# A change to a kernel

A Trainium2 kernel in Tile for eight cores. Each change is traced through the code before it is run; then its result is given, and at the end why.

## The reference

~~~python
import numpy as np
import jax
import jax.numpy as jnp
def _softmax(x, axis=-1):
    return jax.nn.softmax(x, axis=axis)
def _gelu(x):
    return jax.nn.gelu(x, approximate=True)
def _silu(x):
    return jax.nn.silu(x)
def _sigmoid(x):
    return jax.nn.sigmoid(x)
def _layernorm(x, axis=-1, eps=1e-05):
    m = jnp.mean(x, axis=axis, keepdims=True)
    v = jnp.var(x, axis=axis, keepdims=True)
    return (x - m) / jnp.sqrt(v + eps)
def _scatter_add(tgt, idx, src, axis=0):
    return tgt.at[idx].add(src)
def _segment_sum(src, seg, n):
    return jax.ops.segment_sum(src, seg, n)
kernel_name = 'mk_adaln_d1_jaxref_r8_0b6c38'
def setup_float32(seed: int=0):
    np.random.seed(seed)
    _w = jnp.asarray
    def _L0_attn_setup():
        import jax, jax.numpy as jnp
        import numpy as np
        import math
        D_MODEL = 256
        N_HEADS = 16
        D_HEAD = 128
        BATCH = 2
        SEQ = 256
        key = jax.random.key(0)
        ks = jax.random.split(key, 5)
        std = 0.02
        x = jax.random.normal(ks[0], (BATCH, SEQ, D_MODEL), dtype=jnp.float32)
        W_Q = std * jax.random.normal(ks[1], (N_HEADS, D_HEAD, D_MODEL), dtype=jnp.float32)
        W_K = std * jax.random.normal(ks[2], (N_HEADS, D_HEAD, D_MODEL), dtype=jnp.float32)
        W_V = std * jax.random.normal(ks[3], (N_HEADS, D_HEAD, D_MODEL), dtype=jnp.float32)
        W_O = std * jax.random.normal(ks[4], (N_HEADS, D_MODEL, D_HEAD), dtype=jnp.float32)
        return {'x': x, 'W_Q': W_Q, 'W_K': W_K, 'W_V': W_V, 'W_O': W_O}
    _L0_attn_in = _L0_attn_setup()
    def _L0_ffn_setup():
        import jax, jax.numpy as jnp
        import numpy as np
        B, S, D = (4, 256, 256)
        E = 8
        N_SHARE = 2
        N_ROUTED = E - N_SHARE
        H = 1024 // E
        key = jax.random.key(0)
        ks = jax.random.split(key, 12)
        s = 0.02
        return {'x': jax.random.normal(ks[0], (B, S, D), jnp.float32), 'Wg': jax.random.normal(ks[1], (D, E), jnp.float32) * s, 'bg': jnp.zeros((E,), jnp.float32), 'Wgate': jax.random.normal(ks[2], (N_ROUTED, D, H), jnp.float32) * s, 'bgate': jnp.zeros((N_ROUTED, H), jnp.float32), 'Wup': jax.random.normal(ks[3], (N_ROUTED, D, H), jnp.float32) * s, 'bup': jnp.zeros((N_ROUTED, H), jnp.float32), 'Wdown': jax.random.normal(ks[4], (N_ROUTED, H, D), jnp.float32) * s, 'bdown': jnp.zeros((N_ROUTED, D), jnp.float32), 'Ws_up': jax.random.normal(ks[5], (D, N_SHARE * H), jnp.float32) * s, 'bs_up': jnp.zeros((N_SHARE * H,), jnp.float32), 'Ws_down': jax.random.normal(ks[6], (N_SHARE * H, D), jnp.float32) * s, 'bs_down': jnp.zeros((D,), jnp.float32)}
    _L0_ffn_in = _L0_ffn_setup()
    _L0_c = _w((lambda *s: np.random.randn(*s).astype(np.float32) * 0.05)(8, 256))
    _L0_wmod = _w((lambda *s: np.random.randn(*s).astype(np.float32) * 0.05)(256, 6 * 256) * 256 ** (-0.5))
    _d = {'L0_attn_x': _L0_attn_in['x'], 'L0_attn_W_Q': _L0_attn_in['W_Q'], 'L0_attn_W_K': _L0_attn_in['W_K'], 'L0_attn_W_V': _L0_attn_in['W_V'], 'L0_attn_W_O': _L0_attn_in['W_O'], 'L0_ffn_Wg': _L0_ffn_in['Wg'], 'L0_ffn_bg': _L0_ffn_in['bg'], 'L0_ffn_Wgate': _L0_ffn_in['Wgate'], 'L0_ffn_bgate': _L0_ffn_in['bgate'], 'L0_ffn_Wup': _L0_ffn_in['Wup'], 'L0_ffn_bup': _L0_ffn_in['bup'], 'L0_ffn_Wdown': _L0_ffn_in['Wdown'], 'L0_ffn_bdown': _L0_ffn_in['bdown'], 'L0_ffn_Ws_up': _L0_ffn_in['Ws_up'], 'L0_ffn_bs_up': _L0_ffn_in['bs_up'], 'L0_ffn_Ws_down': _L0_ffn_in['Ws_down'], 'L0_ffn_bs_down': _L0_ffn_in['bs_down'], 'L0_c': _L0_c, 'L0_wmod': _L0_wmod}
    _x0 = _d['L0_attn_x']
    _d['L0_attn_x'] = jax.random.normal(jax.random.fold_in(jax.random.key(0), 1), (8, 512, 256), dtype=_x0.dtype)
    del _x0
    return _d
def reference_float32(L0_attn_x, L0_attn_W_Q, L0_attn_W_K, L0_attn_W_V, L0_attn_W_O, L0_ffn_Wg, L0_ffn_bg, L0_ffn_Wgate, L0_ffn_bgate, L0_ffn_Wup, L0_ffn_bup, L0_ffn_Wdown, L0_ffn_bdown, L0_ffn_Ws_up, L0_ffn_bs_up, L0_ffn_Ws_down, L0_ffn_bs_down, L0_c, L0_wmod):
    def _L0_attn_ref(x, W_Q, W_K, W_V, W_O):
        import jax, jax.numpy as jnp
        import numpy as np
        import math
        D_MODEL = 256
        N_HEADS = 16
        D_HEAD = 128
        BATCH = 2
        SEQ = 256
        d_head = W_Q.shape[1]
        seq_len = x.shape[1]
        scale = 1.0 / math.sqrt(d_head)
        q = jnp.einsum('bsd,hed->bhse', x, W_Q)
        k = jnp.einsum('bsd,hed->bhse', x, W_K)
        v = jnp.einsum('bsd,hed->bhse', x, W_V)
        scores = jnp.einsum('bhse,bhme->bhsm', q, k) * scale
        causal = jnp.triu(jnp.ones((seq_len, seq_len), dtype=bool), k=1)
        scores = jnp.where(causal, jnp.float32(-1000000000.0), scores)
        pattern = jax.nn.softmax(scores, axis=-1)
        z = jnp.einsum('bhsm,bhme->bhse', pattern, v)
        out = jnp.einsum('bhse,hde->bsd', z, W_O)
        return out
    def _L0_ffn_ref(x, Wg, bg, Wgate, bgate, Wup, bup, Wdown, bdown, Ws_up, bs_up, Ws_down, bs_down):
        import jax, jax.numpy as jnp
        import numpy as np
        B, S, D = (4, 256, 256)
        E = 8
        N_SHARE = 2
        N_ROUTED = E - N_SHARE
        H = 1024 // E
        b, s, d = x.shape
        T = b * s
        n = Wgate.shape[0]
        xf = x.reshape(T, d)
        gate = xf @ Wg + bg
        vals, ids = jax.lax.top_k(gate, n)
        rows = jnp.arange(T)[:, None]
        masked = jnp.full_like(gate, -jnp.inf).at[rows, ids].set(vals)
        probs = jax.nn.softmax(masked, axis=-1)
        routed_mask = (ids[:, :, None] == jnp.arange(n)).any(axis=1)
        w = probs[:, :n] * routed_mask
        g = jnp.einsum('td,ndh->tnh', xf, Wgate) + bgate
        u = jnp.einsum('td,ndh->tnh', xf, Wup) + bup
        h = jax.nn.silu(g) * u
        eo = jnp.einsum('tnh,nhd->tnd', h, Wdown) + bdown
        routed_out = jnp.einsum('tnd,tn->td', eo, w)
        share = jax.nn.silu(xf @ Ws_up + bs_up) @ Ws_down + bs_down
        return (routed_out + share).reshape(b, s, d)
    x = L0_attn_x
    mod = (_silu(L0_c) @ L0_wmod).reshape(L0_c.shape[0], 6, 1, -1)
    sa, ca, ga, sb, cb, gb = (mod[:, 0], mod[:, 1], mod[:, 2], mod[:, 3], mod[:, 4], mod[:, 5])
    ga = (2 * (ga >= 0) - 1) * jnp.maximum(jnp.abs(ga), 0.25)
    gb = (2 * (gb >= 0) - 1) * jnp.maximum(jnp.abs(gb), 0.25)
    h = _layernorm(x, axis=-1) * (1 + ca) + sa
    x = x + ga * _L0_attn_ref(h, L0_attn_W_Q, L0_attn_W_K, L0_attn_W_V, L0_attn_W_O)
    h = _layernorm(x, axis=-1) * (1 + cb) + sb
    x = x + gb * _L0_ffn_ref(h, L0_ffn_Wg, L0_ffn_bg, L0_ffn_Wgate, L0_ffn_bgate, L0_ffn_Wup, L0_ffn_bup, L0_ffn_Wdown, L0_ffn_bdown, L0_ffn_Ws_up, L0_ffn_bs_up, L0_ffn_Ws_down, L0_ffn_bs_down)
    return x
_drawn_inputs = setup_float32
def setup_float32(seed=0):
    import zlib
    import numpy as np
    out = dict(_drawn_inputs(seed))
    spreads = {'L0_ffn_bg': (0.0, 0.8),
     'L0_ffn_bgate': (0.0, 0.8),
     'L0_ffn_bup': (0.0, 0.8),
     'L0_ffn_bdown': (0.0, 0.8),
     'L0_ffn_bs_up': (0.0, 0.8),
     'L0_ffn_bs_down': (0.0, 1.076)}
    factors = {'L0_attn_W_Q': 8.0,
     'L0_attn_W_K': 8.0,
     'L0_attn_W_V': 6.8,
     'L0_attn_W_O': 6.717,
     'L0_ffn_Wg': 8.0,
     'L0_ffn_Wgate': 8.0,
     'L0_ffn_Wup': 8.0,
     'L0_ffn_Wdown': 8.0,
     'L0_ffn_Ws_up': 4.298,
     'L0_ffn_Ws_down': 4.051}
    for name, (base, spread) in spreads.items():
        noise = np.random.default_rng([zlib.crc32(name.encode()), seed]).standard_normal(out[name].shape)
        drawn = base * np.exp(spread * noise) if base else spread * noise
        out[name] = jnp.asarray(drawn.astype(out[name].dtype))
    for name, factor in factors.items():
        out[name] = (out[name] * factor).astype(out[name].dtype)
    return out
def setup_inputs():
    return {k: jnp.asarray(v).astype(jnp.bfloat16) for k, v in setup_float32(0).items()}
def reference(**inputs):
    out = reference_float32(**{k: v.astype(jnp.float32) for k, v in inputs.items()})
    return jax.tree.map(lambda v: v.astype(jnp.bfloat16), out)
~~~

## The kernel

This version passes the check below.

~~~python
import math
import concourse.bass as bass
import concourse.tile as tile
from concourse import mybir
from concourse.libnrt import ArmIdentity, get_dma_mask_from_physical
F32 = mybir.dt.float32
BF = mybir.dt.bfloat16
ACT = mybir.ActivationFunctionType
ALU = mybir.AluOpType
AX = mybir.AxisListType
POOL = mybir.EngineType.Pool
NH, DH, D, S = 16, 128, 256, 512
NT = 4
TS = ((0, 1, 2), (3,))
NE, H = 6, 128
ZD = 10
SCALE = 1.0 / math.sqrt(DH)
EPS = 1e-5
def input_shard_spec():
    b = ("core_a", "core_b", "hbm")
    return {"L0_attn_x": (b, None, None), "L0_c": (b, None)}
def kernel(tc: tile.TileContext, ins: dict, outs: list) -> None:
    nc = tc.nc
    out = outs[0]
    x = ins["L0_attn_x"]
    with (
        tc.sbuf_pool(name="const", bufs=1) as cst,
        tc.sbuf_pool(name="work", bufs=3) as wk,
        tc.psum_pool(name="ps", bufs=8) as ps,
    ):
        xs = cst.tile([128, NT, D], BF, name="xs")
        rtb = cst.tile([128, 14], BF, name="rtb")
        wmod = cst.tile([128, 2, 6 * D], BF, name="wmod")
        WT = cst.tile([128, 3, 2, NH, 128], BF, name="WT")
        WoT = cst.tile([128, NH, D], BF, name="WoT")
        wg = cst.tile([128, 2, 8], BF, name="wg")
        bg = cst.tile([128, 8], BF, name="bg")
        wga = cst.tile([128, 2, NE, H], BF, name="wga")
        wup = cst.tile([128, 2, NE, H], BF, name="wup")
        wsu = cst.tile([128, 2, 2 * H], BF, name="wsu")
        wdn = cst.tile([128, NE + 2, D], BF, name="wdn")
        bdn = cst.tile([128, D], BF, name="bdn")
        xr = x[0].rearrange("(t p) d -> p t d", p=128)
        cT = cst.tile([128, 2], BF, name="cT")
        nc.sync.dma_start(out=xs[:, 0:2, :], in_=xr[:, 0:2, :])
        nc.scalar.dma_start(out=xs[:, 2:4, :], in_=xr[:, 2:4, :])
        nc.sync.dma_start(out=cT[:], in_=ins["L0_c"][0].rearrange("(k p) -> p k", p=128))
        wmr = ins["L0_wmod"].rearrange("(k p) n -> p k n", p=128)
        def load_t(name, a, b):
            w = ins["L0_attn_" + name][a:b].rearrange("h r c -> (h r) c")
            if name == "W_O":
                dst = WoT[:, a:b, :].rearrange("p h d -> p (h d)")[:, None, :]
            else:
                dst = WT[:, ("W_Q", "W_K", "W_V").index(name), :, a:b, :].rearrange("p k h e -> p k (h e)")
            nc.sync.dma_start_transpose(out=dst, in_=w)
        nc.sync.dma_start(out=wmod[:, :, 0:2 * D], in_=wmr[:, :, 0:2 * D])
        for a, b in ((0, 2), (2, 4)):
            for name in ("W_Q", "W_K", "W_V"):
                load_t(name, a, b)
        nc.sync.dma_start(out=wmod[:, :, 2 * D:], in_=wmr[:, :, 2 * D:])
        for a, b in ((4, 8), (8, 16)):
            for name in ("W_Q", "W_K", "W_V"):
                load_t(name, a, b)
        load_t("W_O", 0, 8)
        def load_ffn(i):
            if i == 0:
                nc.sync.dma_start(out=rtb[:, 0:6], in_=ins["L0_ffn_bgate"].rearrange("n p -> p n"))
                nc.sync.dma_start(out=rtb[:, 6:12], in_=ins["L0_ffn_bup"].rearrange("n p -> p n"))
                nc.sync.dma_start(out=rtb[:, 12:14], in_=ins["L0_ffn_bs_up"].rearrange("(n p) -> p n", p=128))
                nc.sync.dma_start(out=bdn[0:6, :], in_=ins["L0_ffn_bdown"][:, :])
                nc.sync.dma_start(out=bdn[6:7, :], in_=ins["L0_ffn_bs_down"][None, :])
            elif i == 1:
                nc.sync.dma_start(out=wdn[:, 0:NE], in_=ins["L0_ffn_Wdown"].rearrange("n p d -> p n d"))
                nc.sync.dma_start(out=wdn[:, NE:], in_=ins["L0_ffn_Ws_down"].rearrange("(n p) d -> p n d", p=128))
            elif i == 2:
                nc.sync.dma_start(out=wg[:], in_=ins["L0_ffn_Wg"].rearrange("(k p) n -> p k n", p=128))
                nc.sync.dma_start(out=bg[0:1, :], in_=ins["L0_ffn_bg"][None, :])
                nc.sync.dma_start(out=wsu[:], in_=ins["L0_ffn_Ws_up"].rearrange("(k p) n -> p k n", p=128))
            else:
                k = i - 3
                for w, name in ((wga, "L0_ffn_Wgate"), (wup, "L0_ffn_Wup")):
                    nc.sync.dma_start(out=w[:, k], in_=ins[name].rearrange("n (k p) h -> k p n h", p=128)[k])
        ident = cst.tile([128, 128], BF, name="ident")
        nc.gpsimd.memset(ident[:], 1.0)
        nc.gpsimd.affine_select(ident[:], ident[:], [[1, 128]], ALU.is_equal, 0.0, base=0, channel_multiplier=-1)
        mhalf = cst.tile([128, NT], F32, name="mhalf")
        nc.gpsimd.memset(mhalf[:], -0.5)
        nc.gpsimd.memset(bdn[:], 0.0)
        nc.gpsimd.memset(bg[:], 0.0)
        ones = cst.tile([128, 128], BF, name="ones")
        nc.vector.memset(ones[:], 1.0)
        shift = cst.tile([128, 1], F32, name="shift")
        nc.vector.memset(shift[:], -18.0)
        V = cst.tile([128, NT, NH, 130], BF, name="V")
        sel = cst.tile([128, NE, 128], BF, name="sel")
        def ln_stats(src, tiles, name, side=lambda i: None):
            n = len(tiles)
            st = wk.tile([128, n, 6], F32, name="st" + name, tag="st")
            mv = wk.tile([128, n, 2], F32, name="mv" + name, tag="mv")
            rs = wk.tile([128, n], F32, name="rs" + name, tag="rs")
            for i, t in enumerate(tiles):
                nc.vector.bn_stats(st[:, i, :], src[:, t, :])
                side(i)
            for i in range(n):
                nc.vector.bn_aggr(mv[:, i, :], st[:, i, :])
            side(n)
            nc.vector.tensor_scalar(rs[:], mv[:, :, 1], EPS, None, ALU.add)
            nc.gpsimd.tensor_tensor(rs[:], rs[:], mhalf[:, 0:n], ALU.pow)
            return mv, rs
        def ln_apply(src, tiles, dst_bf, stats):
            mv, rs = stats
            for i, t in enumerate(tiles):
                nc.vector.tensor_scalar(dst_bf[:, i, :], src[:, t, :], mv[:, i, 0:1], rs[:, i:i + 1],
                                        ALU.subtract, ALU.mult)
        sc_e = cst.tile([128, 2], F32, name="sc_e")
        sc_r = cst.tile([128, 2], F32, name="sc_r")
        sc_f = cst.tile([128, 2], F32, name="sc_f")
        scT = cst.tile([128, 2, 3], BF, name="scT")
        mod = cst.tile([128, 12], F32, name="mod")
        gcol = cst.tile([128, 4], BF, name="gcol")
        grow = cst.tile([1, 2 * D], BF, name="grow")
        gab = cst.tile([128, 2 * D], BF, name="gab")
        gate = gab[:].rearrange("q (p a) -> q a p", a=4)
        rt = cst.tile([128, 14], F32, name="rt")
        def silu_c(i):
            if i == 0:
                nc.vector.tensor_scalar(sc_e[:], sc_e[:], 1.0, None, ALU.add)
            elif i == 1:
                nc.vector.reciprocal(sc_r[:], sc_e[:])
            elif i == 2:
                nc.vector.tensor_tensor(scT[:, :, 0], cT[:], sc_r[:], ALU.mult)
        def mod_h():
            m_ps = ps.tile([128, 4], F32, name="m_psh", tag="b")
            for j in range(4):
                for k in range(2):
                    nc.tensor.matmul(m_ps[:, j:j + 1], wmod[:, k, j * 128:(j + 1) * 128], scT[:, k, 0:1],
                                     start=(k == 0), stop=(k == 1 and j < 2))
                if j >= 2:
                    nc.tensor.matmul(m_ps[:, j:j + 1], ones[0:1, :], ones[0:1, 0:1], start=False, stop=True)
            nc.vector.tensor_copy(mod[:, 0:4], m_ps[:])
        def silu_split():
            nc.vector.tensor_tensor(sc_f[:], cT[:], sc_r[:], ALU.mult)
            for i in range(3):
                if i:
                    nc.vector.tensor_copy(scT[:, :, i], sc_f[:])
                if i < 2:
                    nc.vector.tensor_tensor(sc_f[:], sc_f[:], scT[:, :, i], ALU.subtract)
        def mod_rest():
            m_ps = ps.tile([128, 8, 3], F32, name="m_psr", tag="b")
            for j in range(4, 12):
                for k in range(2):
                    c = (j if j < 6 else j + 4 if j < 8 else j - 2) * 128
                    w = wmod[:, k, c:c + 128]
                    nc.tensor.matmul(m_ps[:, j - 4, :], w, scT[:, k, :], start=(k == 0), stop=(k == 1))
            nc.vector.tensor_reduce(mod[:, 4:12], m_ps[:], AX.X, ALU.add)
            sg = cst.tile([128, 4], F32, name="gsign")
            m = mod[:, 4:8]
            nc.vector.tensor_scalar(sg[:], m, 0.0, 2.0, ALU.is_ge, ALU.mult)
            nc.vector.tensor_scalar(sg[:], sg[:], -1.0, None, ALU.add)
            nc.vector.tensor_tensor(m, m, sg[:], ALU.mult)
            nc.vector.tensor_scalar(m, m, 0.25, None, ALU.max)
            nc.vector.tensor_tensor(m, m, sg[:], ALU.mult)
            nc.vector.tensor_copy(gcol[:], m)
            nc.vector.tensor_scalar(mod[:, 10:12], mod[:, 10:12], 1.0, None, ALU.add)
        def gate_row(i):
            if i == 0:
                nc.gpsimd.dma_start(out=grow[:], in_=gcol[:])
            else:
                nc.gpsimd.dma_start(out=gab[:], in_=grow[:, None, :].broadcast_to([1, 128, 2 * D]))
        def bias_cols():
            nc.vector.tensor_copy(rt[:], rtb[:])
        hn = cst.tile([128, NT, D], BF, name="hn")
        hT = cst.tile([128, 2, S], BF, name="hT")
        wdg = wdn
        bdg = bdn
        tp1 = {}
        def LN1_t(hf):
            for k in range(2):
                tp = tp1[(hf, k)] = ps.tile([128, 256], BF, name=f"tp{k}{hf}", tag="b")
                for i in range(2):
                    nc.tensor.transpose(tp[:, i * 128:(i + 1) * 128], hn[:, hf * 2 + i, k * 128:(k + 1) * 128],
                                        ident[:])
        def LN1_e(hf):
            c = slice(hf * 256, hf * 256 + 256)
            nc.scalar.activation(hT[:, 0, c], tp1[(hf, 0)][:], ACT.Identity, bias=mod[:, 0:1], scale=mod[:, 2:3])
            nc.vector.tensor_scalar(hT[:, 1, c], tp1[(hf, 1)][:], mod[:, 3:4], mod[:, 1:2], ALU.mult, ALU.add)
        QT = cst.tile([128, NH, S], BF, name="QT")
        KT = cst.tile([128, NH, S], BF, name="KT")
        zT = cst.tile([128, NH, S], BF, name="zT")
        def weights_o(h):
            w = WoT[:, h:h + 2, :].rearrange("e h (a p) -> e h a p", a=2)
            nc.gpsimd.tensor_tensor(w, w, gate[:, None, 0:2, :].broadcast_to([128, 2, 2, 128]), ALU.mult)
        pps = {}
        def proj_pe(h, cs):
            for m in range(2):
                if (h, m) not in pps:
                    pps[(h, m)] = ps.tile([128, S], F32, name=f"qk{h}_{m}", tag="b")
                for k in range(2):
                    nc.tensor.matmul(pps[(h, m)][:, cs], WT[:, m, k, h, :], hT[:, k, cs], start=(k == 0), stop=(k == 1))
        def proj_act(h):
            for m, dst in ((0, QT), (1, KT)):
                nc.scalar.activation(dst[:, h, :], pps.pop((h, m))[:], ACT.Copy)
        def proj(h):
            proj_pe(h, slice(0, S))
            proj_act(h)
        def projv(h):
            for t2 in range(2):
                projv_t(h, t2)
        def projv_t(h, t2):
            p_ps = ps.tile([128, 2, 2, 128], F32, name=f"v{h}_{t2}", tag="b")
            for i in range(2):
                t = t2 * 2 + i
                for k in range(2):
                    nc.tensor.matmul(p_ps[:, i], hT[:, k, t * 128:(t + 1) * 128], WT[:, 2, k, h:h + 2, :],
                                     start=(k == 0), stop=(k == 1))
            nc.vector.tensor_copy(V[:, t2 * 2:t2 * 2 + 2, h:h + 2, 0:128], p_ps[:])
        rls = cst.tile([128, NH, NT], F32, name="rls")
        pts = {}
        zs = {}
        def scores(h, half):
            q0, q1 = TS[half][0] * 128, TS[half][-1] * 128 + 128
            for bi, kts in enumerate(((0,), (1, 2)) if half == 0 else ((0, 1, 2, 3),)):
                n = sum(q1 - max(q0, kt * 128) for kt in kts)
                s_ps = ps.tile([128, n], F32, name=f"s{h}_{half}_{bi}", tag="b")
                P = wk.tile([128, n], BF, name=f"p{h}_{half}_{bi}", tag=f"P{n}_{bi}", bufs=4)
                off, dg = 0, []
                for kt in kts:
                    lo = max(q0, kt * 128)
                    w = q1 - lo
                    nc.tensor.matmul(s_ps[:, off:off + w], KT[:, h, kt * 128:(kt + 1) * 128], QT[:, h, lo:lo + w],
                                     start=True, stop=True)
                    for t in range(lo // 128, q1 // 128):
                        pts[(h, kt, t)] = P[:, off + t * 128 - lo:off + t * 128 - lo + 128]
                    if lo == kt * 128:
                        dg.append(off // 128)
                    off += w
                nc.scalar.activation(P[:], s_ps[:], ACT.Exp, bias=shift[:], scale=SCALE)
                d = P[:].rearrange("p (a b) -> p a b", b=128)[:, dg[0]:dg[-1] + 1:max(1, dg[-1] - dg[0]), :]
                nc.gpsimd.affine_select(d, d, [[0, len(dg)], [1, 128]], ALU.is_ge, 0.0, base=0, channel_multiplier=-1)
        def group(h, half):
            if half == 0:
                return [(h, t) for t in TS[0]], rls[:, h, 0:3], zT[:, h, 0:384]
            return [(h, 3), (h + 1, 3)], rls[:, h:h + 2, 3], zT[:, h:h + 2, 384:512]
        pvs = {}
        def pv(h, half):
            pv_pe(h, half)
            pv_dve(h, half)
        def pv_pe(h, half=1):
            items = group(h, half)[0]
            z_ps = pvs[(h, half)] = ps.tile([128, len(items), 130], F32, name=f"z{h}_{half}", tag="b")
            for i, (g, t) in enumerate(items):
                for kt in range(t + 1):
                    nc.tensor.matmul(z_ps[:, i, 0:129], pts.pop((g, kt, t)), V[:, kt, g, 0:129], start=(kt == 0),
                                     stop=(kt == t))
        def pv_dve(h, half=1):
            items, rl, _ = group(h, half)
            n, z_ps = len(items), pvs.pop((h, half))
            nc.vector.reciprocal(rl, z_ps[:, :, 128])
            z = wk.tile([128, n, 128], BF, name=f"zz{h}_{half}", tag=f"zz{half}", bufs=6)
            nc.vector.tensor_tensor(z[:], z_ps[:, :, 0:128], rl[:, :, None].broadcast_to([128, n, 128]), ALU.mult)
            if half == 0:
                nc.sync.dma_start_transpose(out=zT[:, h, 0:384].rearrange("p (a b) -> p a b", b=128),
                                            in_=z[:].rearrange("p a b -> p (a b)"))
            elif h < ZD:
                nc.sync.dma_start_transpose(out=zT[:, h:h + 2, 384:512], in_=z[:].rearrange("p a b -> p (a b)"))
            else:
                zs[(h, half)] = z
        def ztrans(h):
            if h < ZD:
                return
            items, _, dst = group(h, 1)
            t_ps = ps.tile([128, 2, 128], BF, name=f"zt{h}", tag="b")
            z = zs.pop((h, 1))
            for i in range(2):
                nc.tensor.transpose(t_ps[:, i, :], z[:, i, :], ident[:])
            nc.vector.tensor_copy(dst, t_ps[:])
        acc = {}
        def wout(h, half):
            if h == 0:
                for t in TS[half][0::2]:
                    n = min(2, TS[half][-1] + 1 - t)
                    a = ps.tile([128, n, D], F32, name=f"o{t}", tag="b")
                    for i in range(n):
                        acc[t + i] = a[:, i, :], i == 0
            for t in TS[half]:
                a, first = acc[t]
                nc.tensor.matmul(a, zT[:, h, t * 128:(t + 1) * 128], WoT[:, h, :],
                                 start=(h == 0 and first), stop=(h == NH - 1), skip_group_check=True)
            if h == NH - 1:
                for t in TS[half]:
                    nc.vector.tensor_tensor(x2[:, t, :], acc[t][0], xs[:, t, :], ALU.add)
        x2 = cst.tile([128, NT, D], F32, name="x2")
        TN = [len(t) for t in TS]
        ws = [cst.tile([128, TN[i], 8], BF, name=f"w{i}") for i in range(2)]
        for i in range(2):
            nc.vector.memset(ws[i][:], 1.0)
        h2T_ = [cst.tile([128, 2, TN[i] * 128], BF, name=f"h2T{i}") for i in range(2)]
        hid_ = [cst.tile([128, NE + 2, TN[i] * 128], BF, name=f"hid{i}") for i in range(2)]
        wT_ = [cst.tile([128, TN[i] * 128], BF, name=f"wT{i}") for i in range(2)]
        st2 = {}
        rtr = {}
        def ln2_stats(half, side=lambda i: None):
            st2[half] = ln_stats(x2, TS[half], f"2{half}", side)
        def ln2_norm(half):
            hn2 = wk.tile([128, TN[half], D], BF, name=f"hn2_{half}", tag=f"hn2{half}", bufs=1)
            ln_apply(x2, TS[half], hn2, st2[half])
            st2[half] = hn2
        def ln2_a(half):
            ln2_stats(half)
            ln2_norm(half)
        def ln2_b(half):
            hn2, h2T = st2[half], h2T_[half]
            tps = []
            for k in range(2):
                tp = ps.tile([128, TN[half] * 128], BF, name=f"tp2{half}_{k}", tag="b")
                tps.append(tp)
                for i in range(TN[half]):
                    nc.tensor.transpose(tp[:, i * 128:(i + 1) * 128], hn2[:, i, k * 128:(k + 1) * 128], ident[:])
            nc.scalar.activation(h2T[:, 0, :], tps[0][:], ACT.Identity, bias=mod[:, 8:9], scale=mod[:, 10:11])
            nc.vector.tensor_scalar(h2T[:, 1, :], tps[1][:], mod[:, 11:12], mod[:, 9:10], ALU.mult, ALU.add)
        def router_a(half):
            h2T, n = h2T_[half], TN[half]
            gt_ps = ps.tile([128, n, 8], F32, name=f"gt{half}", tag="b")
            for i in range(n):
                for k in range(2):
                    nc.tensor.matmul(gt_ps[:, i, :], h2T[:, k, i * 128:(i + 1) * 128], wg[:, k, :],
                                     start=(k == 0), stop=False)
                nc.tensor.matmul(gt_ps[:, i, :], ones[:], bg[:], start=False, stop=True)
            gl = wk.tile([128, n, 8], F32, name=f"gl{half}", tag=f"gl{half}", bufs=1)
            srt = wk.tile([128, n, 8], F32, name=f"srt{half}", tag=f"srt{half}", bufs=1)
            msk = wk.tile([128, n, 8], F32, name=f"msk{half}", tag=f"msk{half}", bufs=1)
            sm = wk.tile([128, n], F32, name=f"sm{half}", tag=f"sm{half}", bufs=1)
            for i in range(n):
                nc.vector.max(srt[:, i, :], gt_ps[:, i, :])
            nc.vector.tensor_tensor(gl[:], gt_ps[:], srt[:, :, 0:1].broadcast_to([128, n, 8]), ALU.subtract)
            nc.scalar.activation(gl[:], gl[:], ACT.Tanh, scale=0.5)
            nc.vector.tensor_tensor(msk[:], gt_ps[:], srt[:, :, 5:6].broadcast_to([128, n, 8]), ALU.is_ge)
            rtr[half] = gl, msk, sm
        def router_c(half, side=lambda: None):
            gl, msk, sm = rtr[half]
            nc.vector.scalar_tensor_tensor(msk[:], gl[:], 1.0, msk[:], ALU.add, ALU.mult)
            nc.vector.tensor_scalar(gl[:], gl[:], -1.0, 1.0, ALU.mult, ALU.add)
            side()
            nc.vector.reciprocal(gl[:], gl[:])
        def router_d(half):
            for i in range(3):
                router_e(half, i)
        def router_e(half, i):
            gl, msk, sm = rtr[half]
            if i == 0:
                nc.vector.tensor_tensor(gl[:], msk[:], gl[:], ALU.mult)
            if i == 1:
                nc.vector.tensor_reduce(sm[:], gl[:], AX.X, ALU.add)
            if i < 2:
                return
            nc.vector.reciprocal(sm[:], sm[:])
            nc.vector.tensor_tensor(ws[half][:, :, 0:6], gl[:, :, 0:6],
                                    sm[:, :, None].broadcast_to([128, TN[half], 6]), ALU.mult)
        def router_b(half):
            w_ps = ps.tile([8, TN[half] * 128], BF, name=f"wps{half}", tag="b")
            for i in range(TN[half]):
                nc.tensor.transpose(w_ps[:, i * 128:(i + 1) * 128], ws[half][:, i, :], ident[:])
            nc.scalar.activation(wT_[half][0:8, :], w_ps[:], ACT.Copy)
            if half == 0:
                for n in range(NE):
                    (nc.sync if n < NB else nc.gpsimd).dma_start(out=wB[:, n, :], in_=wT_[0][n:n + 1, None, :].broadcast_to([1, 128, 384]))
        y = hn
        NB = 4
        wB = cst.tile([128, NE, 384], BF, name="wB")
        gus = {}
        def gu_pe(half, n, js=(0, 1)):
            h2T, N = h2T_[half], TN[half] * 128
            if (half, n) not in gus:
                if half == 0:
                    gu = [ps.tile([128, N], F32, name=f"gu{half}_{n}_{j}", tag="b")[:] for j in range(2)]
                else:
                    t = ps.tile([128, 2, N], F32, name=f"gu{half}_{n}", tag="b")
                    gu = [t[:, 0], t[:, 1]]
                gus[(half, n)] = [gu, None]
            for j in js:
                for k in range(2):
                    w = (wga, wup)[j][:, k, n, :] if n < NE else wsu[:, k, j * 128:(j + 1) * 128]
                    nc.tensor.matmul(gus[(half, n)][0][j], w, h2T[:, k, :], start=(k == 0), stop=(k == 1))
        def gu_act(half, n):
            hid, e = hid_[half], gus[(half, n)]
            if n < NE:
                if e[1] is None:
                    e[1] = wk.tile([128, TN[half] * 128], BF, name=f"sg{half}_{n}", tag=f"sg{half}" if (half, n) not in ((0, 4), (0, 5)) else f"sgx{n}", bufs=4 if (half, n) not in ((0, 4), (0, 5)) else 1)
                nc.scalar.activation(e[1][:], e[0][0], ACT.Silu, bias=rt[:, n:n + 1])
            else:
                for j in range(2):
                    nc.scalar.activation(hid[:, NE + j, :], e[0][j], ACT.Silu, bias=rt[:, 12 + j:13 + j])
        def gu_mm(half, n):
            gu_pe(half, n)
            gu_act(half, n)
        def gu_dve(half, n):
            if n < NE:
                gu, sg = gus.pop((half, n))
                nc.vector.scalar_tensor_tensor(hid_[half][:, n, :], gu[1], rt[:, 6 + n:7 + n], sg[:], ALU.add, ALU.mult)
        def ffn_gu(half, n):
            gu_mm(half, n)
            gu_dve(half, n)
        def ffn_w(half, n):
            if half == 0:
                h = hid_[0][:, n, :]
                (nc.gpsimd if n < 2 else nc.vector).tensor_tensor(h, h, wB[:, n, :], ALU.mult)
                return
            wb = ps.tile([128, 3, 128], F32, name=f"wb{half}_{n}", tag="b")
            for j in range(3):
                nc.tensor.matmul(wb[:, j], sel[:, n + j, :], wT_[half][:], start=True, stop=True)
            wbs = wk.tile([128, 3, 128], BF, name=f"wbs{half}_{n}", tag="wbs", bufs=3)
            nc.scalar.activation(wbs[:], wb[:], ACT.Copy)
            h = hid_[1][:, n:n + 3, :]
            nc.vector.tensor_tensor(h, h, wbs[:], ALU.mult)
        def ffn_down(half, i, mid=None, at=0):
            hid, wT, t = hid_[half], wT_[half], TS[half][i]
            y_ps = ps.tile([128, D], F32, name=f"y{half}_{i}", tag="b")
            for k, n in enumerate(((0, NE, NE + 1, 4, 5, 2, 1, 3), (NE, NE + 1, 0, 1, 2, 3, 4, 5))[half]):
                nc.tensor.matmul(y_ps[:], hid[:, n, i * 128:(i + 1) * 128], wdg[:, n, :], start=(k == 0), stop=False)
                if mid and k == at:
                    mid()
            nc.tensor.matmul(y_ps[:], wT[:, i * 128:(i + 1) * 128], bdg[:], start=False, stop=True)
            nc.vector.tensor_tensor(y[:, t, :], y_ps[:], x2[:, t, :], ALU.add)
        def own(t):
            nc.scalar.dma_start(out=out[0, t * 128:(t + 1) * 128], in_=y[:, t, :])
        def last_tile(p, what):
            if "s" in what:
                scores(2 * p, 1)
                scores(2 * p + 1, 1)
            if "v" in what:
                pv(2 * p - 2, 1)
            if "z" in what and p >= 2:
                ztrans(2 * p - 4)
            for g in (2 * p - 10, 2 * p - 9) if "o" in what else ():
                wout(g, 1)
        def row_check():
            ok = wk.tile([128, 2, NH * NT], BF, name="ok", tag="ok", bufs=1)
            r = rls[:].rearrange("p a b -> p (a b)")
            nc.gpsimd.tensor_scalar(ok[:, 0], r, 1e-22, None, ALU.is_ge)
            nc.gpsimd.tensor_scalar(ok[:, 1], r, 1e22, None, ALU.is_le)
            return ok
        def row_sum(ok):
            n = wk.tile([128, 1], BF, name="okn", tag="okn", bufs=1)
            with nc.allow_low_precision("an exact integer count, at most 128 a partition"):
                nc.vector.tensor_reduce(n[:], ok[:].rearrange("p a b -> p (a b)"), AX.X, ALU.add)
            return n
        def row_total(n):
            c_ps = ps.tile([1, 1], F32, name="c_ps", tag="b")
            flag = cst.tile([1, 1], mybir.dt.int32, name="flag")
            nc.tensor.matmul(c_ps[:], ones[:, 0:1], n[:], start=True, stop=True)
            nc.vector.tensor_copy(flag[:], c_ps[:])
            return flag
        def safe_attention():
            nc.vector.tensor_copy(x2[:], xs[:])
            fs = ps.tile([128, S], F32, name="fs", tag="b")
            ft = ps.tile([128, S], BF, name="ft", tag="b")
            with tc.For_i(0, NH) as h:
                hs = bass.ds(h, 1)
                for t in range(NT):
                    n = (t + 1) * 128
                    s_ps, t_ps, z_ps, o_ps = fs[:, 0:n], ft[:, 0:n], fs[:, 0:128], fs[:, 128:128 + D]
                    nc.tensor.matmul(s_ps, QT[:, hs, t * 128:n], KT[:, hs, 0:n], start=True, stop=True)
                    sm = wk.tile([128, S], F32, name=f"fsm{t}", tag="fsm", bufs=2)
                    nc.scalar.activation(sm[:, 0:n], s_ps, ACT.Copy, scale=SCALE)
                    nc.gpsimd.affine_select(sm[:, n - 128:n], sm[:, n - 128:n], [[-1, 128]], ALU.is_ge, -1e9, base=0,
                                            channel_multiplier=1)
                    mx = wk.tile([128, 2], F32, name=f"fmx{t}", tag="fmx", bufs=1)
                    nc.vector.tensor_reduce(mx[:, 0:1], sm[:, 0:n], AX.X, ALU.max)
                    nc.vector.tensor_scalar(sm[:, 0:n], sm[:, 0:n], mx[:, 0:1], None, ALU.subtract)
                    nc.scalar.activation(sm[:, 0:n], sm[:, 0:n], ACT.Exp, accum_out=mx[:, 1:2])
                    nc.vector.reciprocal(mx[:, 1:2], mx[:, 1:2])
                    P = wk.tile([128, S], BF, name=f"fp{t}", tag="P512_0", bufs=4)
                    nc.vector.tensor_scalar(P[:, 0:n], sm[:, 0:n], mx[:, 1:2], None, ALU.mult)
                    for kt in range(t + 1):
                        nc.tensor.transpose(t_ps[:, kt * 128:(kt + 1) * 128], P[:, kt * 128:(kt + 1) * 128], ident[:])
                    PT = wk.tile([128, S], BF, name=f"fpt{t}", tag="P512_0", bufs=4)
                    nc.vector.tensor_copy(PT[:, 0:n], t_ps)
                    for kt in range(t + 1):
                        nc.tensor.matmul(z_ps, V[:, kt, hs, 0:128], PT[:, kt * 128:(kt + 1) * 128],
                                         start=(kt == 0), stop=(kt == t))
                    nc.vector.tensor_copy(zT[:, hs, t * 128:n], z_ps)
                    nc.tensor.matmul(o_ps, zT[:, hs, t * 128:n], WoT[:, hs, :], start=True, stop=True)
                    nc.vector.tensor_tensor(x2[:, t, :], x2[:, t, :], o_ps, ALU.add)
        def redo():
            safe_attention()
            for half in range(2):
                ln2_a(half)
                ln2_b(half)
                if half == 0:
                    router_a(0)
                    router_c(0)
                    router_d(0)
                    router_b(0)
                    for n in range(6):
                        gu_pe(0, n)
                        if n < 4:
                            gu_act(0, n)
                        if n < 3:
                            gu_dve(0, n)
        def prep_ffn(n):
            w = (wdn[:, n] if n < NE + 2 else bdn[:]).rearrange("h (a p) -> h a p", a=2)
            nc.gpsimd.tensor_tensor(w, w, gate[:, 2:4, :], ALU.mult)
        gath = cst.tile([128, 7, NT, D], BF, name="gath")
        def warm(name, n, cols=256):
            d_ps = ps.tile([128, cols], F32, name="warm" + name, tag="b")
            for i in range(n):
                nc.tensor.matmul(d_ps[:].rearrange("p (a b) -> p a b", b=128), ones[:],
                                 ones[:, None, :].broadcast_to([128, cols // 128, 128]), start=True, stop=True)
        def at(f, h, *a):
            if 0 <= h < NH:
                f(h, *a)
        nc.gpsimd.memset(V[:, :, 0:2, 128:130], 1.0)
        ALL = {mybir.EngineType.PE, POOL, mybir.EngineType.SP, mybir.EngineType.DVE, mybir.EngineType.Activation}
        with tc.manual_schedule(engines=ALL):
            nc.scalar.activation(sc_e[:], cT[:], ACT.Exp, scale=-1.0)
            sta = ln_stats(xs, (0, 1), "1a", lambda i: silu_c(i - 2))
            silu_c(1)
            stb = ln_stats(xs, (2, 3), "1b", lambda i: silu_c(i + 2))
            warm("a", 18)
            mod_h()
            ln_apply(xs, (0, 1), hn, sta)
            warm("b", 3)
            LN1_t(0)
            ln_apply(xs, (2, 3), hn[:, 2:4, :], stb)
            LN1_e(0)
            warm("c", 1)
            LN1_t(1)
            LN1_e(1)
            proj_pe(0, slice(0, 256))
            projv_t(0, 0)
            nc.gpsimd.memset(V[:, :, 2:NH, 128:130], 1.0)
            silu_split()
        with tc.manual_schedule(engines={mybir.EngineType.PE, POOL, mybir.EngineType.SP}):
            proj_pe(0, slice(256, S))
            proj_act(0)
            projv_t(0, 1)
            proj(1)
            wos = {5: 0, 7: 2, 8: 4, 9: 6, 10: 8, 11: 10, 12: 12, 13: 14}
            wouts = {h: (h - 6,) for h in range(6, 10)} | {10: (4, 5), 11: (6, 7), 12: (8, 9)}
            wouts |= {12: (8,), 13: (9,), 14: (10, 11), 15: (12,)} | {17: (13,), 18: (14,), 19: (15,)}
            for h in range(NH + 4):
                at(scores, h, 0)
                if h % 2 == 1:
                    at(projv, h + 1)
                if h < NH - 1:
                    at(pv, h - 1, 0)
                at(proj, h + 2)
                for g in wouts.get(h, ()) if h != NH - 1 else ():
                    wout(g, 0)
                if h in wos:
                    weights_o(wos[h])
                if h == 1:
                    mod_rest()
                if 2 <= h < 4:
                    gate_row(h - 2)
                if h == 4:
                    load_t("W_O", 8, 16)
                if 5 <= h < 10:
                    load_ffn(h - 5)
                if h == 1:
                    nc.gpsimd.memset(sel[:], 1.0)
                if h == 3 or h == 4:
                    for w in wT_[h - 3:h - 2]:
                        nc.gpsimd.memset(w[:], 0.0)
                if h == 2:
                    nc.gpsimd.affine_select(sel[:], sel[:], [[1, NE], [0, 128]], ALU.is_equal, 0.0, base=0,
                                            channel_multiplier=-1)
                if h >= NH - 1:
                    last_tile(h - NH + 1, "s")
                if h == NH - 1:
                    pv(h - 1, 0)
                    for g in wouts[h]:
                        wout(g, 0)
                if h == NH:
                    pv(NH - 1, 0)
                if h >= NH:
                    last_tile(h - NH + 1, "v" if h == NH else "vz")
                if 9 <= h < 15:
                    prep_ffn(h - 9)
                elif h >= 17:
                    prep_ffn(h - 11)
        with tc.manual_schedule(engines=ALL):
            last_tile(5, "s")
            ln2_stats(0)
            last_tile(5, "vzo")
            last_tile(6, "svzo")
            bias_cols()
            last_tile(7, "s")
            ln2_norm(0)
            last_tile(7, "vzo")
            wout(6, 1)
            pv_pe(14)
            wout(7, 1)
            pv_dve(14)
            ln2_b(0)
            nc.scalar.activation(sc_e[:], h2T_[0][:, 0, 0:2], ACT.Silu)
            ok = row_check()
            for g in range(8, 12):
                wout(g, 1)
            last_tile(8, "z")
            last_tile(9, "z")
            router_a(0)
            gu_pe(0, 0, (0,))
            gu_act(0, 0)
            def rest():
                for g in range(12, 16):
                    wout(g, 1)
                gu_pe(0, 0, (1,))
            oks = row_sum(ok)
            router_c(0, rest)
            ln2_stats(1, lambda i: router_e(0, i))
            router_e(0, 2)
            nc.gpsimd.memset(gath[:, :, 0, 0], 0.0)
            gu_mm(0, 1)
            ln2_norm(1)
            gu_dve(0, 0)
            gu_mm(0, 2)
            flag = row_total(oks)
            router_b(0)
            gu_mm(0, 3)
            gu_dve(0, 1)
            ln2_b(1)
            gu_dve(0, 2)
            gu_mm(0, 4)
            gu_dve(0, 3)
            gu_mm(0, 5)
        total = nc.values_load(flag[0:1, 0:1], min_val=0, max_val=256 * NH * NT,
                               skip_runtime_bounds_check_because="two tests of 128 * NH * NT rows")
        with tc.If(total != 256 * NH * NT, preferred_fallthrough_block=False):
            redo()
        with tc.manual_schedule(engines={mybir.EngineType.PE, POOL, mybir.EngineType.DVE, mybir.EngineType.Activation}):
            gu_pe(1, 0)
            router_a(1)
            gu_act(1, 0)
            ffn_w(0, 0)
            gu_dve(0, 4)
            gu_mm(0, 6)
            ffn_w(0, 1)
            gu_dve(0, 5)
            ffn_w(0, 4)
            ffn_w(0, 5)
            ffn_w(0, 2)
            gu_mm(1, 1)
            ffn_w(0, 3)
            gu_mm(1, 2)
            gu_mm(1, 3)
            router_c(1, lambda: gu_dve(1, 0))
            gu_mm(1, 4)
            ffn_down(0, 0)
            router_e(1, 0)
            gu_dve(1, 1)
            router_e(1, 1)
            gu_dve(1, 2)
            router_e(1, 2)
            gu_dve(1, 3)
            gu_dve(1, 4)
            ffn_gu(1, 5)
            ffn_gu(1, 6)
            ffn_down(0, 1, lambda: router_b(1), 7)
            own(0)
            def w1():
                ffn_w(1, 0)
                ffn_w(1, 3)
            ffn_down(0, 2, w1, 2)
            own(1)
            own(2)
            ffn_down(1, 0)
            own(3)
        arms = [ArmIdentity(k, n=128) for k in range(128)]
        by_logical = {a.logical: a.pa for a in arms}
        pieces = [(0, 1), (1, 2), (2, 3), (3, 4)]
        with tc.collective(replica_groups=[list(range(8))], shared_outs=[gath[:]], sems=len(pieces)) as cc:
            for arm in tc.SwitchCoreId([POOL, mybir.EngineType.SP], n=128):
                r = arm.logical % 8
                base = arm.logical - r
                dst = by_logical[base]
                for (t0, t1), recv in zip(pieces, cc.sems):
                    if r == 0:
                        inc = sum(bin(get_dma_mask_from_physical(by_logical[base + k].phys, dst.phys)).count("1")
                                  for k in range(1, 8))
                        cc.wait_entry_barrier(synchronizes=[gath[:, :, t0:t1, :]])
                        cc.wait_inc(recv, inc, acquire=[gath[:, :, t0:t1, :]])
                        for t in range(t0, t1):
                            nc.sync.dma_start(out=out[1:8, t * 128:(t + 1) * 128].rearrange("r p d -> p r d"),
                                              in_=gath[:, :, t, :])
                    else:
                        cc.remote_dma(gath[:, r - 1, t0:t1, :], y[:, t0:t1, :], remote_sem=recv, pid=dst.pnc,
                                      routing_id=dst.rid,
                                      dma_engine_mask=get_dma_mask_from_physical(arm.pa.phys, dst.phys))
~~~

## The check

Each version is built for the chip and then run in the instruction-level simulator with its race detector on. The run must end, and the outputs must be finite and agree with the reference within bounds. A version can fail by a data race, a semaphore race, a deadlock, NaN or inf, wrong values, a read of memory that it has not written, or a refusal by the build. The simulator fills memory that was never written with NaN and refuses most reads of bytes that still belong to an earlier tile. Tile gives a tile its slot at its first write; tiles of one tag take their slots in the order in which the code first writes them, while other ready work may be reordered; a deadlock over slots is found when the kernel is built.

## Change 1, to the kernel above

~~~diff
--- before.py
+++ after.py
@@ -589,8 +589,8 @@
             ln2_norm(0)
             last_tile(7, "vzo")
             wout(6, 1)
+            wout(7, 1)
             pv_pe(14)
-            wout(7, 1)
             pv_dve(14)
             ln2_b(0)
             nc.scalar.activation(sc_e[:], h2T_[0][:, 0, 0:2], ACT.Silu)
@@ -656,7 +656,8 @@
             gu_dve(1, 4)
             ffn_gu(1, 5)
             ffn_gu(1, 6)
-            ffn_down(0, 1, lambda: router_b(1), 7)
+            ffn_down(0, 1)
+            router_b(1)
             own(0)
             def w1():
                 ffn_w(1, 0)
~~~

### Trace

1. The diff has two hunks.
   - Hunk 1, third scheduled block: `wout(7, 1)` moves ahead of `pv_pe(14)`. It touches the PSUM accumulator of tile 3 (`acc[3]`), `zT[:, 7, 384:512]`, `WoT[:, 7, :]`, and the slot order of tag "b".
   - Hunk 2, last scheduled block: `ffn_down(0, 1, lambda: router_b(1), 7)` becomes `ffn_down(0, 1)` followed by `router_b(1)`. It touches the tag "b" tiles `y0_1` and `wps1`, plus `wT_[1]`, `y` and `x2`.

2. Hunk 1, data. `wout(7, 1)` runs for t=3 only: `nc.tensor.matmul(a, zT[:, h, t * 128:(t + 1) * 128], WoT[:, h, :], start=(h == 0 and first), ...)`. With h=7, start is False and stop is False. Who writes `zT[:, 7, 384:512]`? `group(6, 1)` covers heads 6 and 7. Since 6 < ZD=10, `pv_dve(6)` issues a DMA transpose into `zT[:, 6:8, 384:512]`. `last_tile(p, "v")` calls `pv(2p-2, 1)`, so head 6 comes at p=4, that is h=19 of the loop. That stands before the third block, so the writer precedes the read in code order, and Tile supplies the wait.

3. Is head 7 accumulated once and in a sane place? `last_tile(5,"o")` gives heads 0 and 1, `last_tile(6)` 2 and 3, `last_tile(7)` 4 and 5; then come wout 6 and 7, then 8 to 11, then 12 to 15. Each head appears once. Addition order over heads is unchanged, because `pv_pe(14)` writes a different tile, `z14_1`.

4. Hunk 1, slots. `wout(7, 1)` makes no tile, since `a` is created only at h == 0. `pv_pe(14)` allocates `z14_1`. The first-write order in tag "b" is unaltered: z14_1, then tp2 tiles. Could the PE queue now block on something that depends on `pv_pe(14)`? `wout(7,1)` needs the DMA transpose of z6_1, whose inputs were produced at p=4, and WoT weights scaled by `weights_o(6)` on Pool at h=9. Neither depends on `pv_pe(14)`. No cycle arises there.

5. Hunk 2, old order. In tile half 0, i=1, the loop over k runs 0..7; at k=7, after the matmul with n=3, `mid()` ran `router_b(1)`. After it came the closing matmul `wT[:, i * 128:...]` and bdg, then the add into `y[:, 1, :]`. The new order runs the closing matmul and add first, then router_b. The closing matmul reads `wT_[0]`, as half is 0, so it does not need router_b(1).

6. Slots for hunk 2: `y0_1` is first written before `wps1` in both orders. Next is `wb1_0` from `w1`, inside `ffn_down(0, 2)`, after `y0_2`. The order y0_1, wps1, y0_2, wb1_0, wb1_3, y1_0 stands. The eight slots are taken in the same sequence of first writes; `y0_1`'s release on Vector now needs its own closing matmul, which precedes the transpose on PE.

7. Does anything read `wT_[1]` before its write? `ffn_w(1, 0)` in `w1` reads `wT_[half][:]` after `ffn_down(0, 2)` starts, called after router_b(1). `ffn_down(1, 0)` reads it later still. The write is `nc.scalar.activation(wT_[half][0:8, :], w_ps[:], ACT.Copy)`. Rows 8 to 127 were zeroed in the loop by `for w in wT_[h - 3:h - 2]` at h=4. For half 1 no `wB` DMA is issued.

8. Is `ws[1]` ready? `router_e(1, 2)` writes it on Vector before `ffn_gu(1, 5)`. The transposes read `ws[1][:, 0, :]`, 128 by 8, into an 8 by 128 BF tile. Vector does not depend on anything later than `y0_1`'s add: it now does the same instructions in the same order, since router_b(1) has only PE and ScalarE work. The ScalarE order against `own(0)` is also unchanged: Copy, then the DMA start.

9. Bank rules: could `wps1`'s transposes disturb `y0_1`'s has_written bits? The Trainium skill's PSUM page says a 2-byte transpose clears its bank's bits. Two live tiles have separate banks here, and the group in `y0_1` is now closed before the transpose, so that exposure only shrinks. The same question for hunk 1: `acc[3]` sits in its own bank and `z14_1`'s start clears another.

10. Weighing: both moves exchange independent PE work on different banks. The riskiest new access is the earlier read of `zT[:, 7, 384:512]`, closed by the transpose issued in `pv_dve(6)` at p=4. No fault stands; the forecast is a pass.

Verdict before the run: it passes the check (chance of passing: 96 in 100).

### Result

The version passed the check.

## Why change 1 passed

A near version gave wrong values:

~~~text
AssertionError: relative error 2.242608e-01 > 2e-2
assert 0.22426080796599854 < 0.02
~~~

From that version to this one:

~~~diff
--- before.py
+++ after.py
@@ -657,5 +657,6 @@
             ffn_gu(1, 5)
             ffn_gu(1, 6)
-            ffn_down(0, 1, lambda: router_b(1), 8)
+            ffn_down(0, 1)
+            router_b(1)
             own(0)
             def w1():
~~~

The easiest place to break was the call of `router_b(1)`. In the scheduled code it is the only place that copies half 1's router weights into `wT_[1]`, through `nc.scalar.activation(wT_[half][0:8, :], w_ps[:], ACT.Copy)`; before it the tile holds the zeros of `nc.gpsimd.memset(w[:], 0.0)`. Change 1 takes the call out of the `mid` argument and writes `router_b(1)` as a statement of its own, ahead of `w1` and `ffn_down(1, 0)`, which read the tile.

The near version passed 8 as `at`. The loop of `ffn_down` enumerates 8 entries, so k runs 0 to 7 and `if mid and k == at:` never holds. The call was silently dropped. `ffn_w(1, 0)` and `ffn_w(1, 3)` then multiplied tile 3's routed hidden values by zeros, and the closing bias matmul added nothing, the shared bias row included. The values were written and finite, so the run ended in a relative error of 2.242608e-01 rather than NaN. This rule comes from the code.

The move itself is sound: the last matmul of `ffn_down(0, 1)` reads `wT_[0]`, and first writes in tag "b" keep their order. In the other hunk `wout(7, 1)` makes no tile and shares no buffer written by `pv_pe(14)`.

On a chip. No chip run of this version is shown, and a pass in the simulator leaves that open.

The trace in hindsight. The forecast was right. Step 4 misnames a tile: the DMA transpose reads the SBUF tile `zz6_1`, while `z6_1` is the PSUM tile it is computed from. Steps 5 and 7 decided it: step 5 gives k as 0 to 7 and shows that the closing matmul reads `wT_[0]`, and step 7 shows that the write of `wT_[1]` stands before its readers. Step 10 named the earlier read of `zT[:, 7, 384:512]` as the riskiest access; the near run points to the presence of the `router_b(1)` call, which step 7 covers. The pass settles for the checker that both reorderings build without a slot deadlock and give the right values. No step rested on left-out lines.

To carry over. When a callback fired at a chosen loop index is moved or retimed, check that the index is inside the loop's range, or that the call is made outright, before the first reader of what it writes; a buffer zeroed earlier hides the loss as finite wrong values.
